# A change to a kernel

A Trainium2 kernel in Tile. Each change is traced through the code before it is run; then its result is given, and at the end why.

## The inputs

The reference program's inputs, by name, type and shape:

~~~text
x: float32 [4, 512, 256]
ctx_768: float32 [4, 64, 192]
L0_xattn_Wq: float32 [256, 256]
L0_xattn_bq: float32 [256]
L0_xattn_Wk: float32 [192, 256]
L0_xattn_bk: float32 [256]
L0_xattn_Wv: float32 [192, 256]
L0_xattn_bv: float32 [256]
L0_xattn_Wo: float32 [256, 256]
L0_xattn_bo: float32 [256]
L0_xattn_ln_g: float32 [256]
L0_xattn_ln_b: float32 [256]
L0_xattn_W1: float32 [256, 1024]
L0_xattn_b1: float32 [1024]
L0_xattn_W2: float32 [1024, 256]
L0_xattn_b2: float32 [256]
L1_xattn_Wq1: float32 [256, 1024]
L1_xattn_Wk1: float32 [256, 1024]
L1_xattn_Wv1: float32 [256, 1024]
L1_xattn_Wo1: float32 [1024, 256]
L1_xattn_bo1: float32 [256]
L1_xattn_Wq2: float32 [256, 1024]
L1_xattn_Wk2: float32 [192, 1024]
L1_xattn_Wv2: float32 [192, 1024]
L1_xattn_Wo2: float32 [1024, 256]
L1_xattn_bo2: float32 [256]
L1_xattn_Wp: float32 [256, 2048]
L1_xattn_bp: float32 [2048]
L1_xattn_Wf: float32 [1024, 256]
L1_xattn_bf: float32 [256]
L1_xattn_g1: float32 [256]
L1_xattn_b1: float32 [256]
L1_xattn_g2: float32 [256]
L1_xattn_b2: float32 [256]
L1_xattn_g3: float32 [256]
L1_xattn_b3: float32 [256]
L2_xattn_pre_w1: float32 [192, 256]
L2_xattn_pre_w2: float32 [256, 256]
L2_xattn_norm_w: float32 [4, 256]
L2_xattn_in_proj_w: float32 [4, 1024, 256]
L2_xattn_conv_w: float32 [4, 512, 4]
L2_xattn_conv_b: float32 [4, 512]
L2_xattn_x_proj_w: float32 [4, 48, 512]
L2_xattn_dt_proj_w: float32 [4, 512, 16]
L2_xattn_dt_proj_b: float32 [4, 512]
L2_xattn_A_log: float32 [4, 512, 16]
L2_xattn_D_param: float32 [4, 512]
L2_xattn_out_proj_w: float32 [4, 256, 512]
L2_xattn_final_norm_w: float32 [256]
L3_xattn_ln1_g: float32 [256]
L3_xattn_ln1_b: float32 [256]
L3_xattn_ln2_g: float32 [256]
L3_xattn_ln2_b: float32 [256]
L3_xattn_ln3_g: float32 [256]
L3_xattn_ln3_b: float32 [256]
L3_xattn_sa_wq: float32 [256, 256]
L3_xattn_sa_bq: float32 [256]
L3_xattn_sa_wk: float32 [256, 256]
L3_xattn_sa_bk: float32 [256]
L3_xattn_sa_wv: float32 [256, 256]
L3_xattn_sa_bv: float32 [256]
L3_xattn_sa_wo: float32 [256, 256]
L3_xattn_sa_bo: float32 [256]
L3_xattn_ca_wq: float32 [256, 256]
L3_xattn_ca_bq: float32 [256]
L3_xattn_ca_wk: float32 [256, 192]
L3_xattn_ca_bk: float32 [256]
L3_xattn_ca_wv: float32 [256, 192]
L3_xattn_ca_bv: float32 [256]
L3_xattn_ca_wo: float32 [256, 256]
L3_xattn_ca_bo: float32 [256]
L3_xattn_mlp_w1: float32 [1024, 256]
L3_xattn_mlp_b1: float32 [1024]
L3_xattn_mlp_w2: float32 [256, 1024]
L3_xattn_mlp_b2: float32 [256]
~~~

## The kernel

This version passes the check below. Parts that the changes do not touch are left out, as marked.

~~~python
from contextlib import ExitStack
import concourse.bass as bass
import concourse.tile as tile
from concourse import mybir
from concourse.masks import make_identity
from concourse._compat import with_exitstack
F32 = mybir.dt.float32
AF = mybir.ActivationFunctionType
ALU = mybir.AluOpType
AX = mybir.AxisListType
PSUM = bass.MemoryType.PSUM
DRAM = bass.MemoryType.DRAM
P = 128
B = 4
T = 512
NT = B * T // P
TPB = T // P
D = 256
DC = D // P
S = 64
CP = 96
H = 16
FF = 1024
L = 4
E = 512
EC = E // P
NS = 16
R = 16
TS = S + T
TH = TS // 2
NR = TS // CP
# ... lines 32 to 43 left out
_COLS = [
    ("l0_bq", 2), ("l0_bk", 2), ("l0_g", 2), ("l0_b", 2), ("l0_b1", 8),
    ("l1_g1", 2), ("l1_b1", 2), ("l1_g2", 2), ("l1_b2", 2), ("l1_g3", 2), ("l1_b3", 2), ("l1_bp", 16),
    ("l2_nw", 2 * L), ("l2_cb", EC * L), ("l2_dtb", EC * L), ("l2_D", EC * L), ("l2_cw", EC * L * 4),
    ("l2_A", EC * L * NS),
# ... lines 49 to 61 left out
def kernel_body(ctx: ExitStack, tc: tile.TileContext, t: dict, out: bass.AP):
    nc = tc.nc
    keep = ctx.enter_context(tc.tile_pool(name="keep", bufs=1))
    ident = keep.tile([P, P], F32, name="ident")
    make_identity(nc, ident)
    cols = keep.tile([P, NCOL], F32, name="cols")
    nc.scalar.dma_start(out=cols, in_=t["cols"])
    ctxT = keep.tile([CP, 2, B, 2, S], F32, name="ctxT")
    nc.scalar.dma_start(out=ctxT, in_=t["ctxT"].rearrange("(c p) b r s -> p c b r s", p=CP))
    mean_w = keep.tile([P, 1], F32, name="mean_w")
    nc.gpsimd.memset(mean_w, 1.0 / D)
# ... lines 73 to 75 left out
    def row(pool, name):
        r = pool.tile([P, D], F32, name=f"row_{name}")
        nc.scalar.dma_start(out=r, in_=t["rows"][_ROW[name]].partition_broadcast(P))
        return r
    def load_w(pool, name, shape, p=P, src=None, **kw):
        w = pool.tile(shape, F32, name=f"w_{name}", **kw)
        nc.sync.dma_start(out=w, in_=(t[name] if src is None else src).rearrange("(c p) n -> p c n", p=p))
        return w
    turn = [0]
    def affine(dst, src, mul=None, add=None):
        turn[0] += 1
        if turn[0] % 2:
            if mul is None and add is None:
                nc.vector.tensor_copy(dst, src)
            elif mul is None:
                nc.vector.tensor_scalar(dst, src, add, None, ALU.add)
            elif add is None:
                nc.vector.tensor_scalar(dst, src, mul, None, ALU.mult)
            else:
                nc.vector.tensor_scalar(dst, src, mul, add, ALU.mult, ALU.add)
        else:
            nc.scalar.activation(
                dst, src, AF.Identity, scale=1.0 if mul is None else mul, bias=0.0 if add is None else add
            )
    def matmul_k(dst, pairs):
        n = len(pairs)
        for i, (a, b) in enumerate(pairs):
            nc.tensor.matmul(dst, a, b, start=(i == 0), stop=(i == n - 1))
    def ln_stats(pool, src):
# ... lines 105 to 110 left out
        nc.vector.tensor_scalar(rstd, mv[:, :, 1], EPS, None, ALU.add)
        nc.scalar.activation(rstd, rstd, AF.Sqrt)
        nc.vector.reciprocal(rstd, rstd)
        return mv, rstd
    def transposed(pool, psum, src, name, g=None, bb=None):
        dst = pool.tile([P, DC, T], F32, name=name, tag=name, bufs=2)
        for c in range(DC):
            ps = psum.tile([P, T], F32, name="ps_tr", tag="pt")
            for j in range(TPB):
                nc.tensor.transpose(ps[:, j * P : (j + 1) * P], src[:, j, c * P : (c + 1) * P], ident)
            affine(dst[:, c, :], ps, None if g is None else col(g, c), None if bb is None else col(bb, c))
        return dst
    def ln_T(pool, psum, src, stats, b, g, bb):
        mv, rstd = stats
        xn = pool.tile([P, TPB, D], F32, name="xn", tag="xn", bufs=2)
        for j in range(TPB):
            i = b * TPB + j
            nc.vector.tensor_scalar(
# ... lines 129 to 144 stand in the diff
        hpc = P // hd
        Kbd = pool.tile([P, nch, B, hpc, S], F32, name="Kbd")
        Vbd = pool.tile([P, B, H // 2, 2, hd], F32, name="Vbd")
        nc.gpsimd.memset(Vbd, 0.0)
        if hd == 64:
            nc.gpsimd.memset(Kbd, 0.0)
        for m in range(nch):
            ps = psum.tile([P, T], F32, name="ps_k", tag="pt")
            matmul_k(
                ps[:, : B * S],
                [(Wk[:, c, m * P : (m + 1) * P], ctxT[:, c, :, 0, :]) for c in range(2)],
            )
            psb = ps[:, : B * S].rearrange("p (b s) -> p b s", b=B)
            if hd == 64:
                for j in range(2):
                    q = slice(j * 64, (j + 1) * 64)
                    nc.vector.tensor_copy(Kbd[q, m, :, j, :], psb[q])
            else:
                kT = pool.tile([P, B, S], F32, name="kT_c", tag="kT_c", bufs=2)
                nc.vector.tensor_scalar(kT, psb, col(bk, m), None, ALU.add)
                nc.vector.tensor_mul(
                    Kbd[:, m],
                    kT.unsqueeze(2).broadcast_to([P, B, hpc, S]),
                    col("mask", 0, 8).unsqueeze(1).unsqueeze(3).broadcast_to([P, B, hpc, S]),
                )
        for b in range(B):
            ps = psum.tile([P, 2, T], F32, name="ps_v", tag="big")
            w = H * hd
# ... lines 173 to 177 left out
                )
            psv = ps.rearrange("p a n -> p (a n)")[:, :w].rearrange("p (h r d) -> p h r d", r=2, d=hd)
            for r in range(2):
                q = slice(r * 64, (r + 1) * 64)
                if bv is None:
                    nc.scalar.copy(Vbd[q, b, :, r, :], psv[q, :, r, :])
                else:
# ... lines 185 to 281 stand in the diff
            for k in range(2):
                at = (m0 + m + k) * P
                matmul_k(ps[:, k, :], [(W[:, c, at : at + P], hT[:, c, :]) for c in range(DC)])
            if bias is None:
                affine(dst[:, m : m + 2, :], ps, scale)
            else:
                for k in range(2):
                    b_col = col(bias, m0 + m + k)
                    if scale is None:
                        nc.vector.tensor_scalar(dst[:, m + k, :], ps[:, k, :], b_col, None, ALU.add)
                    else:
                        nc.vector.tensor_scalar(dst[:, m + k, :], ps[:, k, :], b_col, scale, ALU.add, ALU.mult)
    def ffn(pool, psum, hT, W1, b1, W2, b, x_res, store=None):
        gT = pool.tile([P, FF // P, T], F32, name="gT", tag="gT", bufs=2)
        for f in range(0, FF // P, 2):
            ps = psum.tile([P, 2, T], F32, name="ps_f", tag="big")
            for k in range(2):
                at = (f + k) * P
                matmul_k(ps[:, k, :], [(W1[:, c, at : at + P], hT[:, c, :]) for c in range(DC)])
                nc.scalar.activation(gT[:, f + k, :], ps[:, k, :], AF.Gelu, bias=col(b1, f + k))
        ffn_out(psum, gT, W2, b, x_res, store)
    def ffn_out(psum, gT, W2, b, x_res, store=None):
        for j in range(TPB):
            po = psum.tile([P, T], F32, name="ps_w2", tag="o")
            matmul_k(
                po[:, :D], [(gT[:, f, j * P : (j + 1) * P], W2[:, f, :]) for f in range(FF // P)]
            )
            x = x_res[:, b * TPB + j, :]
            nc.vector.tensor_add(x, po[:, :D], x)
            if store is not None:
                store(b * TPB + j, x)
    def add_bias(x_res, bias, i):
        nc.gpsimd.tensor_add(x_res[:, i, :], x_res[:, i, :], bias)
    def layer0(X, psum):
        with ExitStack() as st:
            wp = st.enter_context(tc.tile_pool(name="w0", bufs=1))
            Wq = load_w(wp, "L0_Wq", [P, DC, D])
            for b in range(B):
                nc.sync.dma_start(
                    out=X[:, b * TPB : (b + 1) * TPB, :],
                    in_=t["x"][b].rearrange("(j p) d -> p j d", p=P),
                )
            Wk = load_w(wp, "L0_Wk", [CP, 2, D], CP)
            Wv = load_w(wp, "L0_Wv", [CP, 2, D], CP)
            Wo = load_w(wp, "L0_Wo", [P, DC, D])
            W1 = load_w(wp, "L0_W1", [P, DC, FF])
            W2 = load_w(wp, "L0_W2", [P, FF // P, D])
            bv, bo, b2 = (row(wp, n) for n in ("l0_bv", "l0_bo", "l0_b2"))
            keep0 = st.enter_context(tc.tile_pool(name="k0", bufs=1))
            out0 = keep0.tile([P, NT, D], F32, name="out0")
            with tc.tile_pool(name="a0", bufs=1) as pool:
                Kbd, Vbd = cross_kv(pool, psum, Wk, Wv, 16, "l0_bk", bv)
                for b in range(B):
# ... lines 335 to 343 stand in the diff
                    nc.gpsimd.tensor_add(X[:, i, :], X[:, i, :], out0[:, i, :])
                    add_bias(X, b2, i)
                for b in range(B):
                    hT = ln_T(pool, psum, out0, stats, b, "l0_g", "l0_b")
                    ffn(pool, psum, hT, W1, "l0_b1", W2, b, X)
    def layer1(X, psum, wp, w):
        with ExitStack() as st:
# ... lines 351 to 353 left out
            for b in range(B):
                hT = ln_T(pool, psum, X, stats, b, "l1_g1", "l1_b1")
                for i in range(b * TPB, (b + 1) * TPB):
                    add_bias(X, bo1, i)
                for g in range(2):
                    qT = pool.tile([P, 4, T], F32, name="qT", tag="qT", bufs=2)
                    kT = pool.tile([P, 4, T], F32, name="kT", tag="kT", bufs=2)
                    V = pool.tile([P, TPB, T], F32, name="V", tag="V", bufs=2)
                    project_T(psum, qT, w["Wq1"], hT, 0.125, m0=4 * g)
                    project_T(psum, kT, w["Wk1"], hT, m0=4 * g)
                    for j in range(0, TPB, 2):
                        ps = psum.tile([P, 2, T], F32, name="ps_v", tag="big")
                        for k in range(2):
                            at = (j + k) * P
                            matmul_k(
                                ps[:, k, :],
                                [(hT[:, c, at : at + P], w["Wv1"][:, c, g * T : (g + 1) * T]) for c in range(DC)],
                            )
                        affine(V[:, j : j + 2, :], ps)
# ... lines 373 to 379 stand in the diff
            for n in ("Wpa", "Wpg"):
                w[n] = load_l1(wp, n)
            Kbd, Vbd = cross_kv(pool, psum, w["Wk2"], w["Wv2"], 64)
            stats = ln_stats(pool, X)
            for b in range(B):
# ... lines 385 to 398 stand in the diff
            stats = ln_stats(pool, X)
            for b in range(B):
                hT = ln_T(pool, psum, X, stats, b, "l1_g3", "l1_b3")
                for i in range(b * TPB, (b + 1) * TPB):
                    add_bias(X, bf, i)
                gT = pool.tile([P, FF // P, T], F32, name="gT", tag="gT", bufs=2)
                for f in range(FF // P):
                    at = f * P
                    ps = psum.tile([P, 2, T], F32, name="ps_f", tag="big")
# ... lines 408 to 410 left out
                    nc.scalar.activation(ge, ps[:, 1, :], AF.Gelu, bias=col("l1_bp", 8 + f))
                    nc.vector.scalar_tensor_tensor(
                        gT[:, f, :], ps[:, 0, :], col("l1_bp", f), ge, ALU.add, ALU.mult
                    )
                ffn_out(psum, gT, w["Wf"], b, X)
    def load_l1(wp, n):
        if n in ("Wk2", "Wv2"):
            return load_w(wp, f"L1_{n}", [CP, 2, FF], CP, tag="w8")
        if n in ("Wo1", "Wo2", "Wf"):
            return load_w(wp, f"L1_{n}", [P, FF // P, D], tag="w8")
        if n in ("Wpa", "Wpg"):
            half = 0 if n == "Wpa" else FF
            return load_w(wp, f"L1_{n}", [P, DC, FF], src=t["L1_Wp"][:, half : half + FF], tag="w8")
        return load_w(wp, f"L1_{n}", [P, DC, FF], tag="w8")
    def to_features(X, hT, psum):
        for b in range(B):
            for c in range(DC):
                ps = psum.tile([P, T], F32, name="ps_tr", tag="pt")
                for j in range(TPB):
                    nc.tensor.transpose(
                        ps[:, j * P : (j + 1) * P], X[:, b * TPB + j, c * P : (c + 1) * P], ident
                    )
                affine(hT[:, c, b, S:], ps)
    def halves(ps):
        return ps[:, :, :TH]
    def split(ap):
        return ap.rearrange("p (a n) -> p a n", a=2)
    def layer2(hT):
        with ExitStack() as st:
            wl = st.enter_context(tc.tile_pool(name="w2", bufs=2))
            one = st.enter_context(tc.tile_pool(name="a2one", bufs=1))
            pool = st.enter_context(tc.tile_pool(name="a2", bufs=2))
            dram = st.enter_context(tc.tile_pool(name="scr", bufs=3, space=DRAM))
            psum = st.enter_context(tc.tile_pool(name="ps2", bufs=2, space=PSUM))
            A = one.tile([P, L, EC, NS], F32, name="A")
            Af = A.rearrange("p l c s -> p (l c s)")
            nc.scalar.activation(Af, col("l2_A", 0, L * EC * NS), AF.Exp)
            nc.vector.tensor_scalar(Af, Af, -1.0, None, ALU.mult)
            w1 = load_w(pool, "L2_pre_w1", [CP, 2, D], CP, tag="dA")
            w2 = load_w(pool, "L2_pre_w2", [P, DC, D], tag="dBu")
            u = pool.tile([P, DC, B * S], F32, name="u", tag="h")
            for m in range(DC):
                ps = psum.tile([P, 2, T], F32, name="ps_p", tag="m")
                matmul_k(
                    ps[:, 0, : B * S],
                    [(w1[:, c, m * P : (m + 1) * P], ctxT[:, c, :, 0, :]) for c in range(2)],
                )
                nc.scalar.activation(u[:, m, :], ps[:, 0, : B * S], AF.Silu)
            for m in range(DC):
# ... lines 460 to 465 stand in the diff
                nc.scalar.activation(sq, h, AF.Square)
                ps = psum.tile([P, 2, T], F32, name="ps_r", tag="m")
                for i in range(NR):
                    matmul_k(
                        ps[:CP, 0, i : i + 1], [(sq[:, c, i * CP : (i + 1) * CP], mean_w) for c in range(DC)]
                    )
                rstd = pool.tile([CP, NR], F32, name="rstd", tag="rstd")
                nc.vector.tensor_scalar(rstd, ps[:CP, 0, :NR], EPS, None, ALU.add)
                nc.scalar.activation(rstd, rstd, AF.Sqrt)
                nc.vector.reciprocal(rstd, rstd)
                ps = psum.tile([P, 2, T], F32, name="ps_rb", tag="m")
                for i in range(NR):
                    o = (i % 3) * CP
                    nc.tensor.matmul(
                        ps[:, i // 3, o : o + CP],
                        rstd[:, i : i + 1].broadcast_to([CP, P]),
                        ident[:CP, :CP],
# ... lines 483 to 504 stand in the diff
                    ps = psum.tile([P, 2, T], F32, name="ps_cv", tag="m")
                    for a in range(2):
                        matmul_k(
                            ps[:, a, :TH],
# ... lines 509 to 517 stand in the diff
                        ps[: R + 2 * NS, a, :TH],
                        [(w["xp"][:, m, :], xi[:, m, a * TH : (a + 1) * TH]) for m in range(EC)],
                    )
                xd = pool.tile([R + 2 * NS, TS], F32, name="xd", tag="xd")
                nc.scalar.copy(split(xd), ps[: R + 2 * NS, :, :TH])
# ... lines 523 to 529 stand in the diff
                    nc.tensor.matmul(
                        ps[:, a, :TH],
                        w["dt"][:, m * P : (m + 1) * P],
                        xd[:R, a * TH : (a + 1) * TH],
                        start=True,
                        stop=True,
                    )
                bias = col("l2_dtb", l * EC + m)
                e = pool.tile([P, TS], F32, name="e", tag="e")
                nc.scalar.activation(split(e), halves(ps), AF.Abs, bias=bias)
                nc.scalar.activation(e, e, AF.Exp, scale=-1.0)
                relu = pool.tile([P, TS], F32, name="relu", tag="relu")
                nc.vector.tensor_scalar(split(relu), halves(ps), bias, 0.0, ALU.add, ALU.max)
                acc = pool.tile([P, TS], F32, name="acc", tag="acc")
                nc.vector.tensor_scalar(acc, e, LOG1P[-1], None, ALU.mult)
                for c in LOG1P[-2::-1]:
                    nc.vector.scalar_tensor_tensor(acc, acc, c, e, ALU.add, ALU.mult)
                dt = pool.tile([P, TS], F32, name="dt", tag="dt", bufs=3)
                nc.vector.tensor_add(dt, acc, relu)
# ... lines 549 to 558 stand in the diff
                        nc.sync.dma_start(out=bc, in_=scr[s : s + 2].partition_broadcast(P))
                        for m, (dt, dtx), y in zip(ms, dts, ys):
                            dA = pool.tile([P, 2, TS], F32, name="dA", tag="dA")
                            dBu = pool.tile([P, 2, TS], F32, name="dBu", tag="dBu")
                            hs = pool.tile([P, 2, TS], F32, name="hs", tag="h")
                            for k in range(2):
                                nc.scalar.activation(dA[:, k, :], dt, AF.Exp, scale=A[:, l, m, s + k : s + k + 1])
                            nc.vector.tensor_mul(
                                dBu, dtx.unsqueeze(1).broadcast_to([P, 2, TS]), bc[:, :, 0, :]
                            )
                            for k in range(2):
                                nc.vector.tensor_tensor_scan(
                                    hs[:, k, :], dA[:, k, :], dBu[:, k, :], 0.0, ALU.mult, ALU.add
                                )
                            nc.vector.tensor_mul(hs, hs, bc[:, :, 1, :])
                            for k in range(2):
                                for a in range(2):
                                    nc.tensor.matmul(
                                        y[:, a, :TH],
                                        ident,
                                        hs[:, k, a * TH : (a + 1) * TH],
                                        start=(s + k == 0),
                                        stop=(s + k == NS - 1),
                                    )
                    for m, y in zip(ms, ys):
                        yx = pool.tile([P, TS], F32, name="yx", tag="yx", bufs=1)
                        nc.vector.scalar_tensor_tensor(
# ... lines 586 to 591 stand in the diff
                        matmul_k(
                            ps[:, a, :TH],
                            [
                                (w["out"][:, m, c * P : (c + 1) * P], zs[:, m, a * TH : (a + 1) * TH])
                                for m in range(EC)
                            ],
                        )
                    h = split(hT[:, c, b, :])
                    nc.vector.tensor_add(h, halves(ps), h)
            def load_layer(l):
                w = {
                    "in": load_w(wl, "in", [P, DC, 2 * E], src=t["L2_in"][l], tag="in"),
                    "xp": load_w(wl, "xp", [P, EC, R + 2 * NS], src=t["L2_xp"][l], tag="xp"),
                    "out": load_w(wl, "out", [P, EC, D], src=t["L2_out"][l], tag="out"),
                }
                w["dt"] = wl.tile([R, E], F32, name="w_dt", tag="dt")
                nc.sync.dma_start(out=w["dt"], in_=t["L2_dt"][l])
                w["dg"] = wl.tile([P, EC, 4, P], F32, name="w_dg", tag="dg", bufs=1)
                for m in range(EC):
                    nc.gpsimd.tensor_mul(
                        w["dg"][:, m],
                        ident.unsqueeze(1).broadcast_to([P, 4, P]),
# ... lines 614 to 624 stand in the diff
        for b in range(B):
            for j in range(TPB):
                i = b * TPB + j
                ps = psum.tile([P, T], F32, name="ps_tr", tag="pt")
                for c in range(DC):
                    nc.tensor.transpose(
                        ps[:, c * P : (c + 1) * P], hT[:, c, b, S + j * P : S + (j + 1) * P], ident
                    )
                sq = pool.tile([P, D], F32, name="sq", tag="sq", bufs=2)
                nc.scalar.activation(sq, ps[:, :D], AF.Square, accum_out=ss[:, i : i + 1])
                nc.vector.tensor_copy(X[:, i, :], ps[:, :D])
        nc.vector.tensor_scalar(ss, ss, 1.0 / D, EPS, ALU.mult, ALU.add)
        nc.scalar.activation(ss, ss, AF.Sqrt)
        nc.vector.reciprocal(ss, ss)
        for i in range(NT):
            nc.vector.scalar_tensor_tensor(X[:, i, :], X[:, i, :], ss[:, i : i + 1], fw, ALU.mult, ALU.mult)
    def layer3(X, psum, wa):
        with ExitStack() as st:
            wp = st.enter_context(tc.tile_pool(name="w3", bufs=1))
            Wcq = load_w(wp, "L3_cq", [P, DC, D])
            Wck = load_w(wp, "L3_ck", [CP, 2, D], CP)
            Wcv = load_w(wp, "L3_cv", [CP, 2, D], CP)
            Wco = load_w(wp, "L3_co", [P, DC, D])
            W1 = load_w(wp, "L3_w1", [P, DC, FF])
            W2 = load_w(wp, "L3_w2", [P, FF // P, D])
            bv, bo, cbv, cbo, mb2 = (row(wp, n) for n in ("l3_bv", "l3_bo", "l3_cbv", "l3_cbo", "l3_mb2"))
            with tc.tile_pool(name="a3s", bufs=1) as pool:
                stats = ln_stats(pool, X)
                for b in range(B):
                    hT = ln_T(pool, psum, X, stats, b, "l3_g1", "l3_b1")
                    for i in range(b * TPB, (b + 1) * TPB):
# ... lines 656 to 669 stand in the diff
                for b in range(B):
                    hT = ln_T(pool, psum, X, stats, b, "l3_g2", "l3_b2")
                    for i in range(b * TPB, (b + 1) * TPB):
# ... lines 673 to 682 stand in the diff
                stats = ln_stats(pool, X)
                for b in range(B):
                    hT = ln_T(pool, psum, X, stats, b, "l3_g3", "l3_b3")
                    for i in range(b * TPB, (b + 1) * TPB):
                        add_bias(X, mb2, i)
                    ffn(pool, psum, hT, W1, "l3_mb1", W2, b, X, store)
    hT_pool = ctx.enter_context(tc.tile_pool(name="hT_pool", bufs=1))
    hT = hT_pool.tile([P, DC, B, TS], F32, name="hT_res")
    with ExitStack() as st:
        wp = st.enter_context(tc.tile_pool(name="w8", bufs=6))
        xp = st.enter_context(tc.tile_pool(name="X1", bufs=1))
        psum = st.enter_context(tc.tile_pool(name="ps1", bufs=2, space=PSUM))
        X = xp.tile([P, NT, D], F32, name="X")
        layer0(X, psum)
        w = {n: load_l1(wp, n) for n in ("Wq1", "Wk1", "Wv1", "Wo1", "Wq2", "Wk2")}
        layer1(X, psum, wp, w)
        to_features(X, hT, psum)
    with ExitStack() as st:
        wp3 = st.enter_context(tc.tile_pool(name="w3a", bufs=1))
        wa = {
# ... lines 703 to 709 stand in the diff
        psum = st.enter_context(tc.tile_pool(name="ps3", bufs=2, space=PSUM))
        X = xp.tile([P, NT, D], F32, name="X")
        with tc.tile_pool(name="a3n", bufs=1) as pool:
            to_tokens(hT, X, pool, psum)
        layer3(X, psum, wa)
def _layout(a):
# ... lines 716 to 718 left out
    def heads(w):
        o = np.zeros(w.shape[:-1] + (H, 32), np.float32)
        o[..., :16] = w.reshape(w.shape[:-1] + (H, 16))
        return o.reshape(w.shape[:-1] + (H * 32,))
    l0, l1, l2, l3 = ({k[9:]: v for k, v in a.items() if k.startswith(f"L{i}_xattn_")} for i in range(4))
    c = {
# ... lines 725 to 730 left out
        "l2_cw": l2["conv_w"].reshape(L * EC, P, 4).transpose(1, 0, 2).reshape(P, -1),
        "l2_A": l2["A_log"].reshape(L * EC, P, NS).transpose(1, 0, 2).reshape(P, -1),
        "l3_g1": vec(l3["ln1_g"]), "l3_b1": vec(l3["ln1_b"]), "l3_g2": vec(l3["ln2_g"]), "l3_b2": vec(l3["ln2_b"]),
        "l3_g3": vec(l3["ln3_g"]), "l3_b3": vec(l3["ln3_b"]),
        "l3_bq": vec(heads(l3["sa_bq"])), "l3_bk": vec(heads(l3["sa_bk"])),
        "l3_cbq": vec(l3["ca_bq"]), "l3_cbk": vec(l3["ca_bk"]), "l3_mb1": vec(l3["mlp_b1"]),
        "mask": np.repeat(np.eye(8, dtype=np.float32), 16, axis=0),
    }
    r = {
        "l0_bv": l0["bv"], "l0_bo": l0["bo"], "l0_b2": l0["b2"], "l1_bo1": l1["bo1"], "l1_bo2": l1["bo2"],
        "l1_bf": l1["bf"], "l2_fw": l2["final_norm_w"], "l3_bv": l3["sa_bv"], "l3_bo": l3["sa_bo"],
        "l3_cbv": l3["ca_bv"], "l3_cbo": l3["ca_bo"], "l3_mb2": l3["mlp_b2"],
    }
    ctxT = a["ctx_768"].transpose(2, 0, 1)
    o = {
        "x": a["x"],
        "cols": np.concatenate([c[n] for n, _ in _COLS], axis=1),
        "rows": np.stack([r[n] for n in _ROWS]),
        "ctxT": np.stack([ctxT, ctxT], axis=2),
# ... lines 750 to 756 stand in the diff
    o.update({f"L0_{n}": l0[n] for n in ("Wq", "Wk", "Wv", "Wo", "W1", "W2")})
    o.update({f"L1_{n}": l1[n] for n in ("Wq1", "Wk1", "Wv1", "Wo1", "Wq2", "Wk2", "Wv2", "Wo2", "Wp", "Wf")})
    return {k: np.ascontiguousarray(v) for k, v in o.items()}
def kernel(**inputs):
    import numpy as np
    import concourse.bacc as bacc
# ... lines 763 to 769 left out
    out = nc.dram_tensor("out_0", (B, T, D), F32, kind="ExternalOutput").ap()
# ... lines 771 to 774 left out
~~~

## The check

Each version is built for the chip and then run in the instruction-level simulator with its race detector on. The run must end, and the outputs must be finite and agree with the reference within bounds. A version can fail by a data race, a semaphore race, a deadlock, NaN or inf, wrong values, a read of memory that it has not written, or a refusal by the build. The simulator fills memory that was never written with NaN and refuses most reads of bytes that still belong to an earlier tile. Tile gives a tile its slot at its first write; tiles of one tag take their slots in the order in which the code first writes them, while other ready work may be reordered; a deadlock over slots is found when the kernel is built. The race detector takes semaphore waits and drains, with what follows from them, as order. Queue order serves between TensorE's matmuls and transposes, except in the row-tile case below; on another engine it does not order a compute instruction's write after an earlier compute instruction's read, whatever the distance. It also counts as data races, when nothing orders them, two engines on one PSUM bank and 32-partition quadrant, reads included; two matmuls from different row tiles of one tiling mode into one bank and quadrant; and two Pool instructions in which different Q7 cores both read or both write the same 16 partitions, the cores being counted from each operand's start partition. A wait on an engine's compute instruction covers its earlier compute instructions. Most reads of SBUF or PSUM bytes last written under another tensor's name are refused, padding included.

## Change 1, to the kernel above

~~~diff
--- before.py
+++ after.py
@@ -129,16 +129,9 @@
                 xn[:, j, :], src[:, i, :], mv[:, i, 0:1], rstd[:, i : i + 1], ALU.subtract, ALU.mult
             )
         return transposed(pool, psum, xn, "hT", g, bb)
-    def attn_out(pool, psum, A, Wo, n, add, dst):
-        AT = pool.tile([P, n, P], F32, name="AT", tag="AT", bufs=2)
-        for c0 in range(0, n, 4):
-            m = min(4, n - c0)
-            ps = psum.tile([P, T], F32, name="ps_at", tag="pt")
-            for c in range(m):
-                nc.tensor.transpose(ps[:, c * P : (c + 1) * P], A[:, (c0 + c) * P : (c0 + c + 1) * P], ident)
-            affine(AT[:, c0 : c0 + m, :].rearrange("p c n -> p (c n)"), ps[:, : m * P])
+    def out_proj(psum, AT, Wo, n, j, add, dst):
         po = psum.tile([P, T], F32, name="ps_wo", tag="o")
-        matmul_k(po[:, :D], [(AT[:, c, :], Wo[:, c, :]) for c in range(n)])
+        matmul_k(po[:, :D], [(AT[:, c, j * P : (j + 1) * P], Wo[:, c, :]) for c in range(n)])
         nc.vector.tensor_add(dst, po[:, :D], add)
     def cross_kv(pool, psum, Wk, Wv, hd, bk=None, bv=None):
         nch = H * hd // P
@@ -185,97 +178,99 @@
                     bvv = bv.rearrange("p (h r d) -> p h r d", r=2, d=hd)
                     nc.vector.tensor_add(Vbd[q, b, :, r, :], psv[q, :, r, :], bvv[q, :, r, :])
         return Kbd, Vbd
-    def cross_tile(pool, psum, qT, j, b, Kbd, Vbd, hd):
+    def cross_group(pool, psum, qT, j0, b, Kbd, Vbd, hd, Wo, add, dst):
         nch = H * hd // P
         w = (P // hd) * S
-        ps = psum.tile([P, 2, T], F32, name="ps_s", tag="big")
-        psf = ps.rearrange("p a n -> p (a n)")
+        pT = pool.tile([P, H // 2, 2, P], F32, name="pT", tag="pT", bufs=2)
+        for jj in range(2):
+            j = j0 + jj
+            ps = psum.tile([P, 2, T], F32, name="ps_s", tag="big")
+            psf = ps.rearrange("p a n -> p (a n)")
+            for m in range(nch):
+                nc.tensor.matmul(
+                    psf[:, m * w : (m + 1) * w],
+                    qT[:, m, j * P : (j + 1) * P],
+                    Kbd[:, m, b].rearrange("p h s -> p (h s)"),
+                    start=True,
+                    stop=True,
+                )
+            sc = psf.rearrange("p (h s) -> p h s", h=H)
+            nm = pool.tile([P, H], F32, name="nm", tag="nm", bufs=3)
+            nc.vector.tensor_reduce(nm, sc, AX.X, ALU.max, negate=True)
+            pr = pool.tile([P, H, S], F32, name="pr", tag="pr", bufs=2)
+            nc.vector.tensor_add(pr, sc, nm.unsqueeze(2).broadcast_to([P, H, S]))
+            nc.scalar.activation(pr, pr, AF.Exp)
+            rs = pool.tile([P, H], F32, name="rs", tag="rs", bufs=3)
+            nc.vector.tensor_reduce(rs, pr, AX.X, ALU.add)
+            nc.vector.reciprocal(rs, rs)
+            nc.vector.tensor_mul(pr, pr, rs.unsqueeze(2).broadcast_to([P, H, S]))
+            prf = pr.rearrange("p h s -> p (h s)")
+            for g in range(2):
+                pp = psum.tile([P, 4, P], F32, name="ps_pt", tag="pt")
+                for c in range(4):
+                    k = 4 * g + c
+                    nc.tensor.transpose(pp[:, c, :], prf[:, k * P : (k + 1) * P], ident)
+                affine(pT[:, 4 * g : 4 * g + 4, jj, :], pp)
+        AT = pool.tile([P, nch, 2 * P], F32, name="AT", tag="AT", bufs=2)
+        ppc = P // (2 * hd)
         for m in range(nch):
-            nc.tensor.matmul(
-                psf[:, m * w : (m + 1) * w],
-                qT[:, m, j * P : (j + 1) * P],
-                Kbd[:, m, b].rearrange("p h s -> p (h s)"),
-                start=True,
-                stop=True,
-            )
-        sc = psf.rearrange("p (h s) -> p h s", h=H)
-        nm = pool.tile([P, H], F32, name="nm", tag="nm", bufs=3)
-        nc.vector.tensor_reduce(nm, sc, AX.X, ALU.max, negate=True)
-        pr = pool.tile([P, H, S], F32, name="pr", tag="pr", bufs=2)
-        nc.vector.tensor_add(pr, sc, nm.unsqueeze(2).broadcast_to([P, H, S]))
-        nc.scalar.activation(pr, pr, AF.Exp)
-        rs = pool.tile([P, H], F32, name="rs", tag="rs", bufs=3)
-        nc.vector.tensor_reduce(rs, pr, AX.X, ALU.add)
-        nc.vector.reciprocal(rs, rs)
-        prf = pr.rearrange("p h s -> p (h s)")
-        pT = pool.tile([P, H // 2, P], F32, name="pT", tag="pT", bufs=2)
-        for g in range(2):
-            pp = psum.tile([P, T], F32, name="ps_pt", tag="pt")
-            for c in range(4):
-                k = 4 * g + c
-                nc.tensor.transpose(pp[:, c * P : (c + 1) * P], prf[:, k * P : (k + 1) * P], ident)
-            affine(pT[:, 4 * g : 4 * g + 4, :].rearrange("p c n -> p (c n)"), pp)
-        if hd == 64:
-            po = psum.tile([P, 2, T], F32, name="ps_o2", tag="big").rearrange("p a n -> p (a n)")
-        else:
-            po = psum.tile([P, T], F32, name="ps_o", tag="o")[:, : H * hd]
-        for k in range(H // 2):
-            nc.tensor.matmul(
-                po[:, k * 2 * hd : (k + 1) * 2 * hd],
-                pT[:, k, :],
-                Vbd[:, b, k].rearrange("p r d -> p (r d)"),
-                start=True,
-                stop=True,
-            )
-        A = pool.tile([P, H * hd], F32, name="A", tag="A", bufs=2)
-        nc.vector.tensor_mul(
-            A.rearrange("p (h d) -> p h d", h=H),
-            po.rearrange("p (h d) -> p h d", h=H),
-            rs.unsqueeze(2).broadcast_to([P, H, hd]),
-        )
-        return A
-    def self_group(pool, psum, b, qT, kT, V, nh, hd, stride, Wo, n_wo, x_res):
+            po = psum.tile([P, T], F32, name="ps_o", tag="o")
+            for k in range(ppc):
+                nc.tensor.matmul(
+                    po[k * 2 * hd : (k + 1) * 2 * hd, : 2 * P],
+                    Vbd[:, b, m * ppc + k].rearrange("p r d -> p (r d)"),
+                    pT[:, m * ppc + k].rearrange("p j n -> p (j n)"),
+                    start=True,
+                    stop=True,
+                )
+            affine(AT[:, m, :], po[:, : 2 * P])
+        for jj in range(2):
+            i = b * TPB + j0 + jj
+            out_proj(psum, AT, Wo, nch, jj, add(i), dst(i))
+    def self_group(pool, psum, b, qT, kT, V, hd, stride, Wo, x_res):
         hpc = P // stride
-        for i in range(TPB):
+        AT = pool.tile([P, 4, T], F32, name="AT", tag="AT")
+        for m in range(4):
+            pTs = [pool.tile([P, TPB, T], F32, name="pT", tag="pT", bufs=hpc + 2) for _ in range(hpc)]
+            for i in range(TPB):
+                for j0 in range(0, hpc, 2):
+                    ps = psum.tile([P, 2, T], F32, name="ps_s", tag="big")
+                    for j in range(2):
+                        q = slice((j0 + j) * stride, (j0 + j) * stride + hd)
+                        nc.tensor.matmul(
+                            ps[:, j, :], qT[q, m, i * P : (i + 1) * P], kT[q, m, :], start=True, stop=True
+                        )
+                    nm = pool.tile([P, 2], F32, name="nm", tag="nm", bufs=4)
+                    nc.vector.tensor_reduce(nm, ps, AX.X, ALU.max, negate=True)
+                    pr = pool.tile([P, 2, T], F32, name="pr", tag="pr", bufs=3)
+                    rs = pool.tile([P, 2], F32, name="rs", tag="rs", bufs=4)
+                    for j in range(2):
+                        nc.scalar.activation(
+                            pr[:, j, :], ps[:, j, :], AF.Exp, bias=nm[:, j : j + 1], accum_out=rs[:, j : j + 1]
+                        )
+                    nc.vector.reciprocal(rs, rs)
+                    for j in range(2):
+                        nc.vector.tensor_scalar(pr[:, j, :], pr[:, j, :], rs[:, j : j + 1], None, ALU.mult)
+                    for j in range(2):
+                        pp = psum.tile([P, TPB, P], F32, name="ps_pt", tag="pt")
+                        for c in range(TPB):
+                            nc.tensor.transpose(pp[:, c, :], pr[:, j, c * P : (c + 1) * P], ident)
+                        affine(pTs[j0 + j][:, :, i * P : (i + 1) * P], pp)
             po = psum.tile([P, T], F32, name="ps_o", tag="o")
-            sums = pool.tile([P, nh], F32, name="sums", tag="sums", bufs=2)
-            for pair in range(nh // 2):
-                ps = psum.tile([P, 2, T], F32, name="ps_s", tag="big")
-                for j in range(2):
-                    h = 2 * pair + j
-                    q = slice((h % hpc) * stride, (h % hpc) * stride + hd)
+            for c in range(TPB):
+                for j in range(hpc):
+                    h = m * hpc + j
                     nc.tensor.matmul(
-                        ps[:, j, :], qT[q, h // hpc, i * P : (i + 1) * P], kT[q, h // hpc, :], start=True, stop=True
-                    )
-                nm = pool.tile([P, 2], F32, name="nm", tag="nm", bufs=4)
-                nc.vector.tensor_reduce(nm, ps, AX.X, ALU.max, negate=True)
-                pr = pool.tile([P, 2, T], F32, name="pr", tag="pr", bufs=3)
-                for j in range(2):
-                    h = 2 * pair + j
-                    nc.scalar.activation(
-                        pr[:, j, :], ps[:, j, :], AF.Exp, bias=nm[:, j : j + 1], accum_out=sums[:, h : h + 1]
-                    )
-                for j in range(2):
-                    h = 2 * pair + j
-                    pp = psum.tile([P, T], F32, name="ps_pt", tag="pt")
-                    for c in range(TPB):
-                        nc.tensor.transpose(pp[:, c * P : (c + 1) * P], pr[:, j, c * P : (c + 1) * P], ident)
-                    pT = pool.tile([P, TPB, P], F32, name="pT", tag="pT", bufs=4)
-                    affine(pT.rearrange("p c n -> p (c n)"), pp)
-                    matmul_k(
-                        po[:, h * hd : (h + 1) * hd],
-                        [(pT[:, c, :], V[:, c, h * hd : (h + 1) * hd]) for c in range(TPB)],
-                    )
-            rs = pool.tile([P, nh], F32, name="rs", tag="rs", bufs=2)
-            nc.vector.reciprocal(rs, sums)
-            A = pool.tile([P, nh * hd], F32, name="A", tag="A", bufs=2)
-            nc.vector.tensor_mul(
-                A.rearrange("p (h d) -> p h d", h=nh),
-                po[:, : nh * hd].rearrange("p (h d) -> p h d", h=nh),
-                rs.unsqueeze(2).broadcast_to([P, nh, hd]),
-            )
-            x = x_res[:, b * TPB + i, :]
-            attn_out(pool, psum, A, Wo, n_wo, x, x)
+                        po[j * stride : (j + 1) * stride, :],
+                        V[:, c, h * stride : (h + 1) * stride],
+                        pTs[j][:, c, :],
+                        start=(c == 0),
+                        stop=(c == TPB - 1),
+                    )
+            affine(AT[:, m, :], po)
+        for j in range(TPB):
+            x = x_res[:, b * TPB + j, :]
+            out_proj(psum, AT, Wo, 4, j, x, x)
     def project_T(psum, dst, W, hT, scale=None, bias=None, m0=0):
         for m in range(0, dst.shape[1], 2):
             ps = psum.tile([P, 2, T], F32, name="ps_q", tag="big")
@@ -335,9 +330,10 @@
                     xT = transposed(pool, psum, X[:, b * TPB : (b + 1) * TPB, :], "xT")
                     qT = pool.tile([P, DC, T], F32, name="qT", tag="qT", bufs=2)
                     project_T(psum, qT, Wq, xT, 0.25, "l0_bq")
-                    for j in range(TPB):
-                        A = cross_tile(pool, psum, qT, j, b, Kbd, Vbd, 16)
-                        attn_out(pool, psum, A, Wo, DC, bo, out0[:, b * TPB + j, :])
+                    for j in range(0, TPB, 2):
+                        cross_group(
+                            pool, psum, qT, j, b, Kbd, Vbd, 16, Wo, lambda i: bo, lambda i: out0[:, i, :]
+                        )
             with tc.tile_pool(name="f0", bufs=1) as pool:
                 stats = ln_stats(pool, out0)
                 for i in range(NT):
@@ -373,7 +369,7 @@
                     if b == B - 1 and g == 1:
                         for n in ("Wv2", "Wo2"):
                             w[n] = load_l1(wp, n)
-                    self_group(pool, psum, b, qT, kT, V, 8, 64, 64, w["Wo1"][:, 4 * g : 4 * g + 4, :], 4, X)
+                    self_group(pool, psum, b, qT, kT, V, 64, 64, w["Wo1"][:, 4 * g : 4 * g + 4, :], X)
         with ExitStack() as st:
             pool = st.enter_context(tc.tile_pool(name="a1c", bufs=1))
             bo2 = row(pool, "l1_bo2")
@@ -385,14 +381,14 @@
                 hT = ln_T(pool, psum, X, stats, b, "l1_g2", "l1_b2")
                 for i in range(b * TPB, (b + 1) * TPB):
                     add_bias(X, bo2, i)
-                qT = pool.tile([P, 8, T], F32, name="qT", tag="qT", bufs=2)
+                qT = pool.tile([P, 8, T], F32, name="qT", tag="qT")
                 project_T(psum, qT, w["Wq2"], hT, 0.125)
                 if b == B - 1:
                     w["Wf"] = load_l1(wp, "Wf")
-                for j in range(TPB):
-                    A = cross_tile(pool, psum, qT, j, b, Kbd, Vbd, 64)
-                    x = X[:, b * TPB + j, :]
-                    attn_out(pool, psum, A, w["Wo2"], 8, x, x)
+                for j in range(0, TPB, 2):
+                    cross_group(
+                        pool, psum, qT, j, b, Kbd, Vbd, 64, w["Wo2"], lambda i: X[:, i, :], lambda i: X[:, i, :]
+                    )
         with ExitStack() as st:
             pool = st.enter_context(tc.tile_pool(name="a1f", bufs=1))
             bf = row(pool, "l1_bf")
@@ -460,6 +456,14 @@
                 ps = psum.tile([P, 2, T], F32, name="ps_p", tag="m")
                 matmul_k(ps[:, 0, : B * S], [(w2[:, c, m * P : (m + 1) * P], u[:, c, :]) for c in range(DC)])
                 nc.vector.tensor_copy(hT[:, m, :, :S], ps[:, 0, : B * S].rearrange("p (b s) -> p b s", b=B))
+            def in_proj(w, hn, m):
+                ps = psum.tile([P, 2, T], F32, name="ps_in", tag="m")
+                for a in range(2):
+                    matmul_k(
+                        ps[:, a, :TH],
+                        [(w["in"][:, c, m * P : (m + 1) * P], hn[:, c, a * TH : (a + 1) * TH]) for c in range(DC)],
+                    )
+                return ps
             def front(l, b, w):
                 h = hT[:, :, b, :]
                 sq = pool.tile([P, DC, TS], F32, name="sq", tag="sq", bufs=1)
@@ -483,22 +487,14 @@
                         start=True,
                         stop=True,
                     )
-                hn = pool.tile([P, DC, TS], F32, name="hn", tag="hn", bufs=1)
+                hn = pool.tile([P, DC, TS], F32, name="hn", tag="hn")
                 for c in range(DC):
                     nc.vector.scalar_tensor_tensor(
                         split(hn[:, c, :]), split(h[:, c, :]), col("l2_nw", l * DC + c), halves(ps), ALU.mult, ALU.mult
                     )
-                def in_proj(m):
-                    ps = psum.tile([P, 2, T], F32, name="ps_in", tag="m")
-                    for a in range(2):
-                        matmul_k(
-                            ps[:, a, :TH],
-                            [(w["in"][:, c, m * P : (m + 1) * P], hn[:, c, a * TH : (a + 1) * TH]) for c in range(DC)],
-                        )
-                    return ps
                 xi = pool.tile([P, EC, TS], F32, name="xi", tag="xi")
                 for m in range(EC):
-                    ps = in_proj(m)
+                    ps = in_proj(w, hn, m)
                     xp = pool.tile([P, 3 + TS], F32, name="xp", tag="xp")
                     nc.gpsimd.memset(xp[:, 0:3], 0.0)
                     nc.scalar.copy(split(xp[:, 3:]), halves(ps))
@@ -509,9 +505,6 @@
                             [(w["dg"][:, m, j, :], xp[:, a * TH + j : a * TH + j + TH]) for j in range(4)],
                         )
                     nc.scalar.activation(split(xi[:, m, :]), halves(ps), AF.Silu, bias=col("l2_cb", l * EC + m))
-                zs = pool.tile([P, EC, TS], F32, name="zs", tag="zs", bufs=1)
-                for m in range(EC):
-                    nc.scalar.activation(split(zs[:, m, :]), halves(in_proj(EC + m)), AF.Silu)
                 ps = psum.tile([P, 2, T], F32, name="ps_x", tag="m")
                 for a in range(2):
                     matmul_k(
@@ -523,7 +516,12 @@
                 scr = dram.tile([NS, 2, TS], F32, name="scr", tag="scr")
                 for k in range(2):
                     nc.sync.dma_start(out=scr[:, k, :], in_=xd[R + k * NS : R + (k + 1) * NS, :])
-                return xi, zs, xd, scr
+                return hn, xi, xd, scr
+            def gate(w, hn):
+                zs = pool.tile([P, EC, TS], F32, name="zs", tag="zs", bufs=1)
+                for m in range(EC):
+                    nc.scalar.activation(split(zs[:, m, :]), halves(in_proj(w, hn, EC + m)), AF.Silu)
+                return zs
             def step_size(l, m, w, xd, xi):
                 ps = psum.tile([P, 2, T], F32, name="ps_dt", tag="m")
                 for a in range(2):
@@ -549,10 +547,12 @@
                 dtx = pool.tile([P, TS], F32, name="dtx", tag="dtx", bufs=3)
                 nc.vector.tensor_mul(dtx, dt, xi[:, m, :])
                 return dt, dtx
-            def scan(l, b, w, xi, zs, xd, scr, after_first=None):
+            def scan(l, b, w, hn, xi, xd, scr, between):
                 for pair in range(EC // 2):
                     ms = (2 * pair, 2 * pair + 1)
                     dts = [step_size(l, m, w, xd, xi) for m in ms]
+                    if pair == 0:
+                        zs = gate(w, hn)
                     ys = [psum.tile([P, 2, T], F32, name="ps_y", tag="y") for _ in ms]
                     for s in range(0, NS, 2):
                         bc = pool.tile([P, 2, 2, TS], F32, name="bc", tag="bc", bufs=3)
@@ -586,6 +586,8 @@
                             split(yx), split(xi[:, m, :]), col("l2_D", l * EC + m), halves(y), ALU.mult, ALU.add
                         )
                         nc.vector.tensor_mul(zs[:, m, :], yx, zs[:, m, :])
+                    if pair == 0:
+                        between()
                 for c in range(DC):
                     ps = psum.tile([P, 2, T], F32, name="ps_out", tag="m")
                     for a in range(2):
@@ -614,11 +616,16 @@
                         col("l2_cw", (l * EC + m) * 4, 4).unsqueeze(2).broadcast_to([P, 4, P]),
                     )
                 return w
-            for l in range(L):
-                w = load_layer(l)
-                for b in range(B):
-                    f = front(l, b, w)
-                    scan(l, b, w, *f)
+            ahead = {}
+            def prepare(n):
+                if n == L * B:
+                    return
+                l, b = divmod(n, B)
+                w = load_layer(l) if b == 0 else ahead[n - 1][0]
+                ahead[n] = (w, *front(l, b, w))
+            prepare(0)
+            for n in range(L * B):
+                scan(*divmod(n, B), *ahead[n], lambda: prepare(n + 1))
     def to_tokens(hT, X, pool, psum):
         fw = row(pool, "l2_fw")
         ss = pool.tile([P, NT], F32, name="ss")
@@ -656,14 +663,20 @@
                         add_bias(X, bo, i)
                     qT = pool.tile([P, 4, T], F32, name="qT", tag="qT", bufs=2)
                     kT = pool.tile([P, 4, T], F32, name="kT", tag="kT", bufs=2)
-                    V = pool.tile([P, TPB, D], F32, name="V", tag="V", bufs=2)
+                    V = pool.tile([P, TPB, T], F32, name="V", tag="V", bufs=2)
+                    Vh = V.rearrange("p c (h r) -> p c h r", r=32)
+                    nc.gpsimd.memset(Vh[:, :, :, 16:], 0.0)
                     project_T(psum, qT, wa["q"], hT, 0.25, "l3_bq")
                     project_T(psum, kT, wa["k"], hT, None, "l3_bk")
                     for j in range(TPB):
                         ps = psum.tile([P, T], F32, name="ps_v", tag="pt")
                         matmul_k(ps[:, :D], [(hT[:, c, j * P : (j + 1) * P], wa["v"][:, c, :]) for c in range(DC)])
-                        nc.vector.tensor_add(V[:, j, :], ps[:, :D], bv)
-                    self_group(pool, psum, b, qT, kT, V, H, 16, 32, wa["o"], DC, X)
+                        nc.vector.tensor_add(
+                            Vh[:, j, :, :16],
+                            ps[:, :D].rearrange("p (h r) -> p h r", r=16),
+                            bv.rearrange("p (h r) -> p h r", r=16),
+                        )
+                    self_group(pool, psum, b, qT, kT, V, 16, 32, wa["o"], X)
             with tc.tile_pool(name="a3c", bufs=1) as pool:
                 Kbd, Vbd = cross_kv(pool, psum, Wck, Wcv, 16, "l3_cbk", cbv)
                 stats = ln_stats(pool, X)
@@ -673,10 +686,10 @@
                         add_bias(X, cbo, i)
                     qT = pool.tile([P, DC, T], F32, name="qT", tag="qT", bufs=2)
                     project_T(psum, qT, Wcq, hT, 0.25, "l3_cbq")
-                    for j in range(TPB):
-                        A = cross_tile(pool, psum, qT, j, b, Kbd, Vbd, 16)
-                        x = X[:, b * TPB + j, :]
-                        attn_out(pool, psum, A, Wco, DC, x, x)
+                    for j in range(0, TPB, 2):
+                        cross_group(
+                            pool, psum, qT, j, b, Kbd, Vbd, 16, Wco, lambda i: X[:, i, :], lambda i: X[:, i, :]
+                        )
             with tc.tile_pool(name="a3f", bufs=1) as pool:
                 def store(i, x):
                     nc.sync.dma_start(out=out[i // TPB, (i % TPB) * P : (i % TPB + 1) * P, :], in_=x)
@@ -703,7 +716,7 @@
             "q": load_w(wp3, "L3_q", [P, DC, 512]),
             "k": load_w(wp3, "L3_k", [P, DC, 512]),
             "v": load_w(wp3, "L3_v", [P, DC, D]),
-            "o": load_w(wp3, "L3_o", [P, DC, D]),
+            "o": load_w(wp3, "L3_o", [P, 4, D]),
         }
         layer2(hT)
         xp = st.enter_context(tc.tile_pool(name="X3", bufs=1))
@@ -750,7 +763,7 @@
         "L2_pre_w1": l2["pre_w1"], "L2_pre_w2": l2["pre_w2"],
         "L2_in": l2["in_proj_w"].transpose(0, 2, 1), "L2_out": l2["out_proj_w"].transpose(0, 2, 1),
         "L2_xp": l2["x_proj_w"].transpose(0, 2, 1), "L2_dt": l2["dt_proj_w"].transpose(0, 2, 1),
-        "L3_q": heads(l3["sa_wq"].T), "L3_k": heads(l3["sa_wk"].T), "L3_v": l3["sa_wv"].T, "L3_o": l3["sa_wo"].T,
+        "L3_q": heads(l3["sa_wq"].T), "L3_k": heads(l3["sa_wk"].T), "L3_v": l3["sa_wv"].T, "L3_o": heads(l3["sa_wo"]).T,
         "L3_cq": l3["ca_wq"].T, "L3_ck": l3["ca_wk"].T, "L3_cv": l3["ca_wv"].T, "L3_co": l3["ca_wo"].T,
         "L3_w1": l3["mlp_w1"].T, "L3_w2": l3["mlp_w2"].T,
     }
~~~

### Trace

1. Hunks in order.
- `attn_out` becomes `out_proj`: one `o` bank, `AT` sliced by token block.
- `cross_tile` becomes `cross_group`: `pT` [P,8,2,P], `AT` [P,nch,256], tags `big`, `pt`, `o`.
- `self_group`: `AT` [P,4,T] in one buffer, `pT` [P,4,T] with `bufs=hpc + 2`, outputs placed on partition slices of `po`.
- Layer 0, 1 and 3 callers; layer 1 cross `qT` drops to one buffer.
- Layer 2: `in_proj` hoisted, `hn` goes from one buffer to two, `gate` split off, `prepare`/`between` run the next front after pair 0.
- Layer 3: `V` widens from D to T with a Pool memset; `L3_o` becomes [P,4,D] with padded rows.

2. `cross_group`, hd=16: `ppc = 128 // 32 = 4`. The matmuls write `po[k*32:(k+1)*32, :256]`, 1 KiB inside one bank, each in its own quadrant. Does a later `start=True` clear an earlier group? The Trainium skill's PSUM page limits the clear to the bank and the quadrants written, so no. Contraction uses all 128 rows, so there is one row tile and four column tiles. For hd=64, `ppc = 1` and the output fills 128 partitions. Pair `m*ppc + k` puts heads in channel order, matching `Wo[:, c, :]`. `Vbd` is zeroed off its diagonal blocks and `pT` partitions are (head in pair, s), so the values agree. Normalising before PV leaves the result unchanged.

3. `self_group`, scores: row tiles `j*stride` write `ps[:, j, :]`, a separate bank per j. Does the next pair hit a bank still in use by another row tile? It takes the other `big` slot, and the third pair takes a slot only after the reduce and exp readers of the first, which waited on its matmuls. That closes it.

4. `self_group`, PV: for stride 32 the four j write quadrants 0 to 3; for stride 64 they write two quadrants each. `start=(c == 0)` interleaved over j clears only its own quadrants, and c=1..3 then accumulate. V slices end at 16*32=512 and 8*64=512. Legal and correct.

5. Slots for `pT`: are hpc live tiles plus the next m's tiles able to block? All hpc tiles of m are first written at i=0, in order 0,1,2,3. Their last reads are the PV matmuls, which precede m+1's writes in code and depend on nothing from m+1. No cycle. `AT` in one buffer is read by the four `out_proj` calls before the next call writes it.

6. Layer 3 values: the memset covers `Vh[..., 16:]` and `tensor_add` covers `:16`, so all 32 columns are written. `heads(l3["sa_wo"]).T` is [512,256], loaded as four chunks of 128. Rows 16..31 of each head are zero in both, so the padding adds zero.

7. Layer 2 order: `prepare(0)`, then scan n runs pair 0, then front n+1, then pair 1. `ahead[n]` is (w, hn, xi, xd, scr), matching the signature of `scan`. At n+1, `xi` and `hn` need two slots, and `xi`, `xd` and `hn` have them; tile n-1 was finished. `zs` in one buffer is next written by `gate` of n+1, after the output projection of n. `dg` with one buffer is last read in front(l,3), before `load_layer(l+1)`. The lambda is called at once, so `n` is right. PSUM is 2x2 `m` plus 2x2 `y` banks, eight in all.

8. Space, since tiles grew. Common bytes per partition: ident 512, `cols` 460*4 padded to 1856, `ctxT` 4096, `mean_w` 32, `hT_res` 2*4*576*4=18432. Sum 24928. The limit from the SBUF page is 224 less 16 KiB, about 208 KiB.

9. Layer 1 self phase: 24928 + `w8` 49152 + X 16384 = 90464. Pool: bo1 1024, xn 8192, hT 8192, qT/kT/V 49152, AT 8192, pT 4*8192=32768, pr 12288, small tiles 576. Total about 210800, under the limit by roughly 2 KB. Cross phase: about 198000 with one `qT`; a second would give about 214400.

10. Layer 2: 24928 + w3a (4096+4096+2048+4096=14336) = 39264. `w2` pool: 16384+1536+8192+4096+8192=38400. A: 1024. Pool a2: h, dA, dBu 9216 each; sq 4608; rstd 64; hn 9216; xi 18432; xp 4672; zs 9216; xd, e, relu, acc 4608 each; dt and dtx 13824; bc 27648; yx 2304. The pool sums to 27648+4608+64+9216+18432+4672+9216+18432+13824+27648+2304=136064. Total 214752, above 212992 by 1760. The earlier version gives 208096, so this is new: `hn` adds 4608 and `o` 2048.

11. Layer 3 self phase: 39264 + X 16384 + w3 weights 24576 + five rows 5120 = 85344. Pool a3s: xn 8192, hT 8192, qT 16384, kT 16384, V 16384, AT 8192, pT 6*8192=49152, pr 12288: 135168. Total 220512 before small tiles, about 7700 above the limit. All these pools are open together: `w3` lives in layer 3's stack, `w3a` and `X3` outside it. The previous phase was far smaller, with pT 4*2048 and V 8192.

12. Could the limit be wider? Only if the 16 KiB scratch were not reserved; the lines constructing `nc` are left out. The printed facts give about 208 KiB.

13. Weighing: dataflow, slots and bank use close. The space sums for layers 2 and 3 exceed the usable bytes, the second by a clear margin, and allocation is settled when the kernel is built. The forecast is a refusal for lack of SBUF space; the doubt is the unseen scratch setting.

Verdict before the run: the build refuses it (chance of passing: 27 in 100).

### Result

The version was refused by the build.

~~~text
ValueError: Not enough space for pool "a2" with 132.875 kb per partition, max_allocated=0 in MemoryType.SB. There was 131 kb per partition left
  Pool allocated at kernel.py:438
  line 785, in kernel: kernel_body(tc, t, out)
~~~

## Trying a fix

Step 10 found this fault: its 136064 bytes for `a2` are the message's 132.875 kb, against 131 kb left, 1920 bytes short. Step 11 shows the same slip in `a3s`. Dropping a second `acc` buffer and capping `pT` at four buffers supplies the room while `hn` keeps both buffers.

~~~diff
--- before.py
+++ after.py
@@ -232,5 +232,5 @@
         AT = pool.tile([P, 4, T], F32, name="AT", tag="AT")
         for m in range(4):
-            pTs = [pool.tile([P, TPB, T], F32, name="pT", tag="pT", bufs=hpc + 2) for _ in range(hpc)]
+            pTs = [pool.tile([P, TPB, T], F32, name="pT", tag="pT", bufs=4) for _ in range(hpc)]
             for i in range(TPB):
                 for j0 in range(0, hpc, 2):
@@ -539,5 +539,5 @@
                 relu = pool.tile([P, TS], F32, name="relu", tag="relu")
                 nc.vector.tensor_scalar(split(relu), halves(ps), bias, 0.0, ALU.add, ALU.max)
-                acc = pool.tile([P, TS], F32, name="acc", tag="acc")
+                acc = pool.tile([P, TS], F32, name="acc", tag="acc", bufs=1)
                 nc.vector.tensor_scalar(acc, e, LOG1P[-1], None, ALU.mult)
                 for c in LOG1P[-2::-1]:
~~~

One `acc` buffer saves 2304 bytes, so `a2` takes 130.625 kb of 131. Four `pT` buffers take 16384 bytes off layer 3's self phase, about 205 KB in all; layer 1 already had four. Each `acc` ends at the add into `dt`. In layer 3 the next `pT` set waits only for earlier PV matmuls, so no slot cycle arises. The remaining risk is a race or a wrong value that the refusal hid. Chance of passing: 85 in 100.

The patched version passed the check.

The run confirms that every pool now fits and that no race, deadlock or wrong value was hidden; the patched version was not run on a chip. The patch cures the fault for the check. It gives up the second `acc` buffer and, in layer 3, the two spare `pT` slots for the next `m`. No run tested the `pT` edit alone. `hn` is another place: `gate` reads it last, before `between()`.

## Why change 1 failed

All pools open at one time must fit together in a partition; the message applies this to `a2`. In layer 2 either growth alone would have fitted: with `hn` in one buffer the pool is 131456 bytes, and with `o` at its old 2048 bytes there would have been 128 bytes to spare. The kernel before the change was protected by `bufs=1` on `hn` and the smaller `o`.

On a chip. The build refuses this version, so no program exists and nothing reaches a chip.

The trace in hindsight. The forecast of a refusal was right, and step 10's pool sum decided it. Its "above 212992 by 1760" is false: the message gives 1920. The missing 160 bytes lie in the limit of 212992, not in step 8's "Sum 24928".

Step 7 says that `hn` needs two slots at n+1, which is false: `gate` reads tile n last, in pair 0 before `between()`, so one would serve. `xi` does need two. Step 12's doubt about a wider limit is settled by the 131 kb left. Step 9 rested partly on the left-out opening of the layer 1 pool.

Step 11's overflow in layer 3 was never shown by a message of its own, since the refusal came at `a2` and both edits were run together. By its sum, the patched version stands at 204128 bytes before small tiles.

To carry over. When a change adds a buffer or a tile, or widens a tile, in a pool that is open together with others, re-add every open pool in bytes at each phase, since two growths that each fit alone can exceed the space together.
